# Rescheduling the second layer norm, the output projection and the expert bias within each round of a five-engine graph-transformer pipeline

A Trainium2 kernel in raw Bass, reviewed for correctness before it was run.

## The reference

~~~python
import numpy as np
import jax
import jax.numpy as jnp
def _softmax(x, axis=-1):
    return jax.nn.softmax(x, axis=axis)
def _gelu(x):
    return jax.nn.gelu(x, approximate=True)
def _silu(x):
    return jax.nn.silu(x)
def _sigmoid(x):
    return jax.nn.sigmoid(x)
def _layernorm(x, axis=-1, eps=1e-05):
    m = jnp.mean(x, axis=axis, keepdims=True)
    v = jnp.var(x, axis=axis, keepdims=True)
    return (x - m) / jnp.sqrt(v + eps)
def _scatter_add(tgt, idx, src, axis=0):
    return tgt.at[idx].add(src)
def _segment_sum(src, seg, n):
    return jax.ops.segment_sum(src, seg, n)
kernel_name = 'mk_adj_ffn_d1_adj_r2_5cd2df'
def setup_inputs(seed: int=0):
    np.random.seed(seed)
    _w = jnp.asarray
    def _rec_inputs():
        import jax
        import jax.numpy as jnp
        _gk = jax.random.key(seed)
        x = -0.0005207 + 1.001 * jax.random.normal(jax.random.fold_in(_gk, 1), (8, 1024, 128), jnp.float32)
        _a = jax.random.bernoulli(jax.random.fold_in(_gk, 2), 0.015625, (1024, 1024))
        _a = jnp.logical_or(_a, jnp.swapaxes(_a, -1, -2))
        _a = jnp.logical_or(_a, jnp.eye(1024, dtype=bool))
        adj = _a.astype(jnp.int32)
        return (x, adj)
    x, adj = _rec_inputs()
    def _L0_gnn_setup():
        import jax, jax.numpy as jnp
        import numpy as np
        import math
        CHUNK = 128
        NUM_HEADS = 4
        EPS = 1e-05
        key = jax.random.key(seed)
        ks = jax.random.split(key, 12)
        B, N, F = (4, 1024, 128)
        x = jax.random.normal(ks[0], (B, N, F), dtype=jnp.float32)
        adj_matrix = jax.random.randint(ks[1], (N, N), 0, 2, dtype=jnp.int32)
        s = 1.0 / math.sqrt(F)
        Wq = jax.random.normal(ks[2], (F, F), dtype=jnp.float32) * s
        bq = jnp.zeros((F,), dtype=jnp.float32)
        Wk = jax.random.normal(ks[3], (F, F), dtype=jnp.float32) * s
        bk = jnp.zeros((F,), dtype=jnp.float32)
        Wv = jax.random.normal(ks[4], (F, F), dtype=jnp.float32) * s
        bv = jnp.zeros((F,), dtype=jnp.float32)
        Wo = jax.random.normal(ks[5], (F, F), dtype=jnp.float32) * s
        bo = jnp.zeros((F,), dtype=jnp.float32)
        gamma = jnp.ones((F,), dtype=jnp.float32)
        beta = jnp.zeros((F,), dtype=jnp.float32)
        return {'x': x, 'adj_matrix': adj_matrix, 'Wq': Wq, 'bq': bq, 'Wk': Wk, 'bk': bk, 'Wv': Wv, 'bv': bv, 'Wo': Wo, 'bo': bo, 'gamma': gamma, 'beta': beta}
    _L0_gnn_all = _L0_gnn_setup()
    _L0_gnn_in = {k: v for k, v in _L0_gnn_all.items() if k in ('Wq', 'bq', 'Wk', 'bk', 'Wv', 'bv', 'Wo', 'bo', 'gamma', 'beta')}
    del _L0_gnn_all
    def _L0_ffn_setup():
        import jax, jax.numpy as jnp
        import numpy as np
        B, S, D, E, H, K = (4, 2048, 128, 8, 256, 2)
        key = jax.random.key(seed)
        ks = jax.random.split(key, 6)
        x = jax.random.normal(ks[0], (B, S, D), jnp.float32)
        Wg = jax.random.normal(ks[1], (D, E), jnp.float32) * 0.02
        bg = jnp.zeros((E,), jnp.float32)
        W1 = jax.random.normal(ks[2], (E, D, H), jnp.float32) * 0.02
        b1 = jnp.zeros((E, H), jnp.float32)
        W2 = jax.random.normal(ks[3], (E, H, D), jnp.float32) * 0.02
        b2 = jnp.zeros((E, D), jnp.float32)
        return {'x': x, 'Wg': Wg, 'bg': bg, 'W1': W1, 'b1': b1, 'W2': W2, 'b2': b2}
    _L0_ffn_all = _L0_ffn_setup()
    _L0_ffn_in = {k: v for k, v in _L0_ffn_all.items() if k in ('Wg', 'bg', 'W1', 'b1', 'W2', 'b2')}
    del _L0_ffn_all
    return {'x': x, 'adj': adj, 'L0_gnn_Wq': _L0_gnn_in['Wq'], 'L0_gnn_bq': _L0_gnn_in['bq'], 'L0_gnn_Wk': _L0_gnn_in['Wk'], 'L0_gnn_bk': _L0_gnn_in['bk'], 'L0_gnn_Wv': _L0_gnn_in['Wv'], 'L0_gnn_bv': _L0_gnn_in['bv'], 'L0_gnn_Wo': _L0_gnn_in['Wo'], 'L0_gnn_bo': _L0_gnn_in['bo'], 'L0_gnn_gamma': _L0_gnn_in['gamma'], 'L0_gnn_beta': _L0_gnn_in['beta'], 'L0_ffn_Wg': _L0_ffn_in['Wg'], 'L0_ffn_bg': _L0_ffn_in['bg'], 'L0_ffn_W1': _L0_ffn_in['W1'], 'L0_ffn_b1': _L0_ffn_in['b1'], 'L0_ffn_W2': _L0_ffn_in['W2'], 'L0_ffn_b2': _L0_ffn_in['b2']}
def reference(x, adj, L0_gnn_Wq, L0_gnn_bq, L0_gnn_Wk, L0_gnn_bk, L0_gnn_Wv, L0_gnn_bv, L0_gnn_Wo, L0_gnn_bo, L0_gnn_gamma, L0_gnn_beta, L0_ffn_Wg, L0_ffn_bg, L0_ffn_W1, L0_ffn_b1, L0_ffn_W2, L0_ffn_b2):
    import jax
    import jax.numpy as jnp
    def _L0_gnn_ref(x, adj_matrix, Wq, bq, Wk, bk, Wv, bv, Wo, bo, gamma, beta):
        import jax, jax.numpy as jnp
        import numpy as np
        import math
        CHUNK = 128
        NUM_HEADS = 4
        EPS = 1e-05
        B, N, Fin = x.shape
        H = NUM_HEADS
        Dout = Wq.shape[0]
        Dh = Dout // H
        Nc = N // CHUNK
        q = (x @ Wq.T + bq).reshape(B, N, H, Dh).transpose(0, 2, 1, 3)
        k = (x @ Wk.T + bk).reshape(B, N, H, Dh).transpose(0, 2, 1, 3)
        v = (x @ Wv.T + bv).reshape(B, N, H, Dh).transpose(0, 2, 1, 3)
        kc = k.reshape(B, H, Nc, CHUNK, Dh)
        vc = v.reshape(B, H, Nc, CHUNK, Dh)
        scores = jnp.einsum('bhnd,bhjcd->bhnjc', q, kc) / jnp.sqrt(jnp.asarray(Dh, dtype=q.dtype))
        scores = jnp.clip(scores, -10.0, 10.0)
        mask = adj_matrix.reshape(N, Nc, CHUNK)[None, None]
        scores = jnp.where(mask == 0, jnp.asarray(-10.0, scores.dtype), scores)
        attn = jax.nn.softmax(scores, axis=-1)
        ctx = jnp.einsum('bhnjc,bhjcd->bhnd', attn, vc)
        ctx = ctx.transpose(0, 2, 1, 3).reshape(B, N, Dout)
        out = ctx @ Wo.T + bo
        out = out + x
        mu = jnp.mean(out, axis=-1, keepdims=True)
        var = jnp.mean(jnp.square(out - mu), axis=-1, keepdims=True)
        out = (out - mu) * jax.lax.rsqrt(var + EPS) * gamma + beta
        return out
    def _L0_ffn_ref(x, Wg, bg, W1, b1, W2, b2):
        import jax, jax.numpy as jnp
        import numpy as np
        B, S, D, E, H, K = (4, 2048, 128, 8, 256, 2)
        Bv, Sv, Dv = x.shape
        gate_scores = x @ Wg + bg
        _, idx = jax.lax.top_k(gate_scores, K)
        mask = jax.nn.one_hot(idx, E, dtype=x.dtype).sum(axis=-2)
        xf = x.reshape(-1, Dv)
        mf = mask.reshape(-1, E)
        h = jax.nn.gelu(jnp.einsum('td,edh->teh', xf, W1) + b1[None], approximate=False)
        y = jnp.einsum('teh,ehd->ted', h, W2) + b2[None]
        out = jnp.einsum('ted,te->td', y, mf)
        return out.reshape(Bv, Sv, Dv)
    x = x + _L0_gnn_ref(_layernorm(x, axis=-1), adj, L0_gnn_Wq, L0_gnn_bq, L0_gnn_Wk, L0_gnn_bk, L0_gnn_Wv, L0_gnn_bv, L0_gnn_Wo, L0_gnn_bo, L0_gnn_gamma, L0_gnn_beta)
    x = x + _L0_ffn_ref(_layernorm(x, axis=-1), L0_ffn_Wg, L0_ffn_bg, L0_ffn_W1, L0_ffn_b1, L0_ffn_W2, L0_ffn_b2)
    return x
_drawn_inputs = setup_inputs
def setup_inputs(seed=0):
    import zlib
    import numpy as np
    out = dict(_drawn_inputs(seed))
    spreads = {'L0_gnn_bq': (0.0, 0.1),
     'L0_gnn_bk': (0.0, 2.0),
     'L0_gnn_bv': (0.0, 0.1),
     'L0_gnn_bo': (0.0, 0.279),
     'L0_gnn_gamma': (1.0, 0.2),
     'L0_gnn_beta': (0.0, 0.1),
     'L0_ffn_bg': (0.0, 0.1),
     'L0_ffn_b1': (0.0, 0.574),
     'L0_ffn_b2': (0.0, 0.1)}
    factors = {}
    for name, (base, spread) in spreads.items():
        noise = np.random.default_rng([zlib.crc32(name.encode()), seed]).standard_normal(out[name].shape)
        drawn = base * np.exp(spread * noise) if base else spread * noise
        out[name] = jnp.asarray(drawn.astype(out[name].dtype))
    for name, factor in factors.items():
        out[name] = (out[name] * factor).astype(out[name].dtype)
    return out
~~~

## The kernel before

This version passed the check below.

Parts that the change does not touch are left out, as marked.

~~~python
from contextlib import ExitStack
import numpy as np
import concourse.bass as bass
from concourse import mybir
F32 = mybir.dt.float32
F32R = mybir.dt.float32r
I32 = mybir.dt.int32
U32 = mybir.dt.uint32
ALU = mybir.AluOpType
ACT = mybir.ActivationFunctionType
P = 128
BATCH, SEQ, D = 8, 1024, 128
HEADS, DH = 4, 32
EXPERTS, HIDDEN = 8, 256
BLOCK = 512
TILES = BLOCK // P
BLOCKS = BATCH * SEQ // BLOCK
CHUNKS = SEQ // P
STEPS = CHUNKS * HEADS // 2
SQUARES = BLOCK // DH
SLICES = EXPERTS * HIDDEN // P
BURST = SLICES // 2
HALF = TILES
E_RING = 4
LN_EPS = 1e-5
SCORE_SCALE = 1.0 / float(np.sqrt(DH))
P_LOW = float(np.exp(np.float32(-10.0)))
P_HIGH = float(np.exp(np.float32(10.0)))
CONTEXT_LAG, TURN_LAG, SCALE_LAG = 3, 4, 5
BURST_BANK = (0, 1, 0, 1, 2, 0, 1, 2)
BURST_BEFORE = (None, None, 0, 1, None, 2, 3, 4)
Y_BANK = (0, 1, 0, 2) * 2
FIRST, LAST = -3, BLOCKS + 2
LOOP_FROM, LOOP_TO = 5, 12
SHARED = [(0, "xnT", 2), (1, "gate", -2), (2, "k", 2), (3, "maskT", -2), (4, "v", 2), (5, "b2", -2),
          (6, "q", 2), (9, "proj", -1), (15, "x2T", -1)]
AT = {name: at for at, name, _ in SHARED}
OFFSET = {name: d for _, name, d in SHARED}
class Round:
    def __init__(self, i, c):
        self.i, self.c = i, c
        self.loop = not isinstance(i, int)
        self.u = None if self.loop else 2 * i + c
    def lin(self, per, add):
        return 2 * per * self.i + (per * self.c + add)
# ... lines 46 to 51 left out
    def has_pair(self, s, d=0):
        return self.loop or 0 <= STEPS * self.u + s + d < STEPS * BLOCKS
    def chunk(self, s, lag):
        if (s - lag) % 2 or not self.has_pair(s, -lag):
            return None
        return (0 if s >= lag else -1), (s - lag) % STEPS // 2
    def upto(self, step, back=0):
        def count(u):
            return sum(1 for r in range(FIRST, u + 1) for at, _, d in SHARED
# ... lines 61 to 64 left out
        return self.lin(per, count(LOOP_FROM) - per * LOOP_FROM - per * back)
    def shared(self, name, back=0):
        return self.upto(AT[name], back)
def need(eng, sem, value):
# ... lines 69 to 79 left out
def graph_transformer_layer(nc, x, adjT, wqT, bq, wkT, bk, wvT, bv, woT, bo, gamma, beta,
                            wg, bg, w1, b1T, w2, b2, out):
    ctx = ExitStack()
    with ctx:
        def sb(name, shape, dt=F32):
            return ctx.enter_context(nc.sbuf_tensor(name, shape, dt))
        def sem(name):
            return ctx.enter_context(nc.semaphore(name))
# ... lines 88 to 93 left out
        scratch = nc.dram_tensor("xn_plus_bo_scratch", (BLOCKS, P, TILES, D), F32).ap()
# ... lines 95 to 120 left out
        ctx_sum = sb("ctx_sum", [P, 2, SQUARES, DH])
        x_in = sb("x_in", [P, TILES, D])
        xn = sb("xn", [P, TILES, D])
        xnbo = sb("xnbo", [P, TILES, D])
        xnT_hi = sb("xnT_hi", [P, BLOCK], F32R)
        xnT_lo = sb("xnT_lo", [P, BLOCK], F32R)
        q_hi = sb("q_hi", [P, BLOCK], F32R)
        q_lo = sb("q_lo", [P, BLOCK], F32R)
        k_hi = [sb(f"k_hi{k}", [P, BLOCK], F32R) for k in range(2)]
        k_lo = [sb(f"k_lo{k}", [P, BLOCK], F32R) for k in range(2)]
        v_new = [sb(f"v_new{k}", [P, HALF, D]) for k in range(2)]
        ctxT = sb("ctxT", [P, BLOCK])
        ctxT_hi = sb("ctxT_hi", [P, BLOCK], F32R)
        ctxT_lo = sb("ctxT_lo", [P, BLOCK], F32R)
        x_post = sb("x_post", [P, TILES, D])
        xnbo_post = sb("xnbo_post", [P, TILES, D])
        res = sb("res", [P, TILES, D])
        x2 = sb("x2", [P, TILES, D])
        xn2 = sb("xn2", [P, TILES, D])
        xn2T_hi = [sb(f"xn2T_hi{k}", [P, BLOCK], F32R) for k in range(2)]
        xn2T_lo = [sb(f"xn2T_lo{k}", [P, BLOCK], F32R) for k in range(2)]
        gates = sb("gates", [P, TILES, EXPERTS])
        best = sb("best", [P, TILES, 8])
        best_at = sb("best_at", [P, TILES, 8], U32)
        is_second = sb("is_second", [P, TILES, EXPERTS])
        gate_lo = sb("gate_lo", [P, TILES, EXPERTS])
        chosen = sb("chosen", [P, 2, TILES, EXPERTS])
        chosenT = sb("chosenT", [EXPERTS, BLOCK])
        hidden = sb("hidden", [P, BURST, BLOCK])
        y_part = sb("y_part", [P, 2, TILES, D])
        y_sum = sb("y_sum", [P, 2, TILES, D])
        primed = sb("primed", [P, 1])
        def bank(name):
            return ctx.enter_context(nc.psum_tensor(name, [P, BLOCK], F32))
# ... lines 155 to 158 left out
        shared_ps = bank("shared_ps")
        hidden_ps = [bank("hidden_ps0"), bank("hidden_ps1"), shared_ps]
        expert_ps = [hidden_ps[0], hidden_ps[1], y_ps]
        consts_loaded = sem("consts_loaded")
        adj_loaded = sem("adj_loaded")
# ... lines 164 to 179 left out
        ctxT_split = sem("ctxT_split")
        shared_filled = sem("shared_filled")
        shared_drained = sem("shared_drained")
        hi_ready = {n: sem(f"hi_ready_{n}") for n in ("xnT", "q", "k", "ctxT", "x2T")}
        x_loaded = sem("x_loaded")
        post_loaded = sem2("post_loaded")
        xnbo_stored = sem2("xnbo_stored")
# ... lines 187 to 189 left out
        y_stored = sem2("y_stored")
        ln = {}
        for n in ("first", "second", "third"):
            ln[n] = dict(stats=sb(f"ln_stats_{n}", [P, TILES, 6]), mv=sb(f"ln_mv_{n}", [P, TILES, 2]),
                         rstd=sb(f"ln_rstd_{n}", [P, TILES]), s_stats=sem(f"ln_stats_ready_{n}"),
                         s_mv=sem(f"ln_mv_ready_{n}"), s_eps=sem(f"ln_eps_added_{n}"),
                         s_rstd=sem(f"ln_rstd_ready_{n}"), s_out=sem(f"ln_out_ready_{n}"))
        xnbo_ready = sem("xnbo_ready")
        x_beta_ready = sem("x_beta_ready")
        res_ready = sem("res_ready")
        res_scaled = sem("res_scaled")
        x2_ready = sem("x2_ready")
        gates_ready = sem("gates_ready")
        gate_lo_ready = sem("gate_lo_ready")
        best_ready = sem("best_ready")
        best_at_ready = sem("best_at_ready")
        ranks_ready = sem("ranks_ready")
        chosen_ready = sem("chosen_ready")
        hidden_pre = sem("hidden_pre")
        hidden_ready = sem("hidden_ready")
        hidden_used = sem("hidden_used")
        table_primed = sem("table_primed")
# ... lines 212 to 216 left out
        W_Q, W_K, W_V, W_O = range(4)
        KEYS = HALF * P
        block = ctx.enter_context(nc.Block())
        @block.sync
        def _(sp):
            def load(dst, src):
                sp.dma_start(dst, src).then_inc(consts_loaded, 16)
            def row(ap, n):
                return ap.rearrange("(a n) -> a n", a=1).to_broadcast([P, n])
# ... lines 226 to 240 left out
            def body(u):
# ... lines 242 to 265 left out
                if u.has(3):
                    need(sp, ln["first"]["s_out"], u.lin(1, 3))
                    sp.dma_start(x_in[:], x_blocks[u.lin(1, 3)]).then_inc(x_loaded, 16)
                if u.has(-1):
                    need(sp, x2_ready, u.lin(1, -1))
                    need(sp, xnbo_stored[u.par(-1)], u.twos(-1, 16))
                    sp.dma_start(x_post[:], x_blocks[u.lin(1, -1)]).then_inc(post_loaded[u.par(-1)], 16)
                    sp.dma_start(xnbo_post[:], scratch[u.lin(1, -1)]).then_inc(post_loaded[u.par(-1)], 16)
                if u.has(1) and not u.par(1):
                    copy_kv()
                if u.has(-3):
                    need(sp, y_added, u.lin(EXPERTS, -2 * EXPERTS))
                    sp.dma_start(out_blocks[u.lin(1, -3)], y_sum[:, u.par(-3), :, :]).then_inc(y_stored[u.par(-3)], 16)
                if u.has(3):
                    need(sp, xnbo_ready, u.lin(1, 4))
                    sp.dma_start(scratch[u.lin(1, 3)], xnbo[:]).then_inc(xnbo_stored[u.par(3)], 16)
            rounds(sp, body)
            for k in range(2):
                sp.wait_ge(y_stored[k], 16 * BLOCKS // 2)
                sp.wait_ge(xnbo_stored[k], 16 * BLOCKS // 2)
        @block.tensor
        def _(pe):
            def fill(name, u, emit):
                need(pe, shared_drained, u.shared(name) + (-1))
                if name in ("xnT", "gate") and u.has(-3):
                    need(pe, hidden_ready, u.lin(SLICES, -2 * SLICES))
                if name in ("proj", "x2T") and u.has(-2):
                    need(pe, hidden_ready, u.lin(SLICES, BURST - 2 * SLICES))
                emit().then_inc(shared_filled, 1)
            def transposes(src):
                for t in range(TILES):
                    last = pe.transpose(shared_ps[:, t * P:(t + 1) * P], src[:, t, :], ident[:])
                return last
            def three(dst, l_hi, l_lo, r_hi, r_lo):
                pe.matmul(dst, l_hi, r_hi, start=True, stop=False)
                pe.matmul(dst, l_hi, r_lo, start=False, stop=False)
                return pe.matmul(dst, l_lo, r_hi, start=False, stop=True)
            def shared_use(name, u):
                if name == "xnT":
                    need(pe, ln["first"]["s_out"], u.lin(1, 3))
                    fill(name, u, lambda: transposes(xn))
                elif name in ("q", "k"):
                    w = W_Q if name == "q" else W_K
                    if name == "k":
                        need(pe, weights_split, 1)
                    fill(name, u, lambda: three(shared_ps[:], w_hi[:, w, :], w_lo[:, w, :], xnT_hi[:], xnT_lo[:]))
                elif name == "v":
                    def emit():
                        for t in range(TILES):
                            cols = slice(t * P, (t + 1) * P)
                            last = three(shared_ps[:, cols], xnT_hi[:, cols], xnT_lo[:, cols],
                                         w_hi[:, W_V, :], w_lo[:, W_V, :])
                        return last
                    fill(name, u, emit)
                elif name == "proj":
                    need(pe, ctxT_split, u.lin(1, 0))
                    def emit():
                        for t in range(TILES):
                            cols = slice(t * P, (t + 1) * P)
                            last = three(shared_ps[:, cols], ctxT_hi[:, cols], ctxT_lo[:, cols],
                                         w_hi[:, W_O, :], w_lo[:, W_O, :])
                        return last
                    fill(name, u, emit)
                elif name == "x2T":
                    need(pe, ln["third"]["s_out"], u.lin(1, 0))
                    fill(name, u, lambda: transposes(xn2))
                elif name == "gate":
                    def emit():
                        b = u.par(-2)
                        for t in range(TILES):
                            cols = slice(t * P, (t + 1) * P)
                            dst = shared_ps[:, 2 * t * EXPERTS:2 * (t + 1) * EXPERTS]
                            both = wg_hi_lo[:].rearrange("p a e -> p (a e)")
                            pe.matmul(dst, xn2T_hi[b][:, cols], both, start=True, stop=False)
                            last = pe.matmul(dst, xn2T_lo[b][:, cols], both, start=False, stop=True)
                        return last
                    fill(name, u, emit)
                elif name == "maskT":
                    need(pe, chosen_ready, u.lin(1, -1))
                    def emit():
                        for t in range(TILES):
                            last = pe.transpose(shared_ps[0:EXPERTS, t * P:(t + 1) * P],
                                                chosen[:, u.par(-2), t, :], ident[:])
                        return last
                    fill(name, u, emit)
                elif name == "b2":
                    def emit():
                        for t in range(TILES):
                            last = pe.matmul(shared_ps[:, t * P:(t + 1) * P], chosenT[:, t * P:(t + 1) * P],
                                             b2_sb[:], start=True, stop=True)
                        return last
                    fill(name, u, emit)
            def scores(u, s, hh):
# ... lines 359 to 366 left out
                pe.matmul(scores_ps[hh][:], k_stack[:, h, j * P:(j + 1) * P], q_stack[u.par()][:, h, :],
                          start=True, stop=True).then_inc(score_ready, 1)
            def context(u, rnd, j):
                if j == 0 and u.par(rnd) == 0:
                    pe.wait_ge(v_copied[0], u.twos(rnd, 16))
# ... lines 372 to 374 left out
                need(pe, ctx_turned, u.lin(CHUNKS, CHUNKS * rnd + j))
                for dst, weights in ((ctx_ps, v_sb), (z_ps, None)):
                    for h in range(HEADS):
                        rows_of = slice(DH * h, DH * (h + 1))
                        left = ones[:] if weights is None else weights[:, j, rows_of]
                        last = pe.matmul(dst[rows_of, :], left, probs[:, (2 * j + h // 2) % E_RING, h % 2, :],
                                         start=True, stop=True)
                last.then_inc(ctx_ready, 1)
            def first_products(u, k0):
                b = u.par(-2)
                if k0 == 0:
                    need(pe, shared_drained, u.shared("x2T", back=1))
                for k in range(BURST):
                    if BURST_BEFORE[k] is not None:
                        need(pe, hidden_ready, u.lin(SLICES, k0 + BURST_BEFORE[k] + 1 - 2 * SLICES))
                    elif BURST_BANK[k] == 2:
                        need(pe, shared_drained, u.upto(BURST - 1 if k0 == 0 else STEPS - 1))
                    else:
                        need(pe, y_masked, u.lin(EXPERTS, k0 // 2 - BURST_BANK[k] - 1 - 2 * EXPERTS))
                    cols = slice((k0 + k) * P, (k0 + k + 1) * P)
                    three(hidden_ps[BURST_BANK[k]][:], w1_hi[:, cols], w1_lo[:, cols], xn2T_hi[b][:], xn2T_lo[b][:])\
                        .then_inc(hidden_pre, 1)
            def second_product(u, k, back):
                need(pe, hidden_ready, u.lin(SLICES, k + 1 - back * SLICES))
                e = k // 2
                ps = expert_ps[Y_BANK[e]]
                if k % 2 == 0 and e % 4 >= 2:
                    need(pe, y_masked, u.lin(EXPERTS, (e - 1 if e % 4 == 2 else e - 3) - back * EXPERTS))
                elif k % 2 == 0:
                    need(pe, hidden_ready, u.lin(SLICES, (k // BURST + 1) * BURST - back * SLICES))
                for t in range(TILES):
                    last = pe.matmul(ps[:, t * P:(t + 1) * P], hidden[:, k % BURST, t * P:(t + 1) * P],
                                     w2_sb[:, k, :], start=(k % 2 == 0 and t == 0),
                                     stop=(k % 2 == 1 and t == TILES - 1), skip_group_check=True)
                last.then_inc(hidden_used, 1)
            pe.wait_ge(pool_consts, 2)
            def body(u):
                for s in range(STEPS):
                    if u.has_pair(s):
                        scores(u, s, 0)
                        scores(u, s, 1)
                    due = u.chunk(s, CONTEXT_LAG)
                    if due is not None:
                        context(u, *due)
                    if s < BURST and u.has(-3):
                        second_product(u, BURST + s, 3)
                    if s >= BURST and u.has(-2):
                        second_product(u, s - BURST, 2)
                    for at, name, d in SHARED:
                        if at == s and u.has(d):
                            shared_use(name, u)
                    if s in (BURST - 1, STEPS - 1) and u.has(-2):
                        first_products(u, 0 if s < BURST else BURST)
            rounds(pe, body)
        @block.scalar
        def _(act):
            act.wait_ge(consts_loaded, 16 * 16)
            def hi_part(u, name, dst, free, bias=None):
                need(act, shared_filled, u.shared(name))
                for s_, v_ in free:
                    need(act, s_, v_)
                if bias is None:
                    ins = nc.scalar.activation(dst, shared_ps[:], ACT.Copy)
                else:
                    ins = nc.scalar.activation(dst, shared_ps[:], ACT.Identity, bias=bias)
                ins.then_inc(hi_ready[name], 1)
            def gelu(u, k0):
                for k in range(k0, k0 + BURST):
                    need(act, hidden_pre, u.lin(SLICES, k + 1 - 2 * SLICES))
                    need(act, hidden_used, u.lin(SLICES, k + 1 - BURST - 2 * SLICES))
                    nc.scalar.activation(hidden[:, k % BURST, :], hidden_ps[BURST_BANK[k % BURST]][:], ACT.Gelu,
                                         bias=b1_sb[:, k:k + 1]).then_inc(hidden_ready, 1)
            def prime_gelu(u, k0):
                n = u.lin(2, (1 if k0 == 0 else 2) - 4)
                need(act, table_primed, n - 1 if isinstance(n, int) else n + (-1))
                nc.scalar.activation(primed[:], b1_sb[:, 0:1], ACT.Gelu).then_inc(table_primed, 1)
            def mask_expert(u, e, back):
                need(act, hidden_used, u.lin(SLICES, 2 * e + 2 - back * SLICES))
                need(act, y_added, u.lin(EXPERTS, e - 1 - back * EXPERTS))
                need(act, chosen_ready, u.lin(1, 1 - back))
                for t in range(TILES):
                    last = nc.scalar.activation(y_part[:, e % 2, t, :],
                                                expert_ps[Y_BANK[e]][:, t * P:(t + 1) * P], ACT.Copy,
                                                scale=chosen[:, u.par(-back), t, e:e + 1])
                last.then_inc(y_masked, 1)
            def body(u):
                for s in range(STEPS):
# ... lines 462 to 470 left out
                    if s % 2 == 0 and s >= 10 and u.has(-2):
                        mask_expert(u, (s - 10) // 2, 2)
                    if s in (BURST - 1, STEPS - 1) and u.has(-2):
                        prime_gelu(u, 0 if s < BURST else BURST)
                    if s == 5 and u.has(-1):
                        if u.has(-2):
                            need(act, shared_filled, u.shared("proj", back=1))
                        need(act, ctxT_ready, u.lin(1, 0))
                        nc.scalar.activation(ctxT_hi[:], ctxT[:], ACT.Copy).then_inc(hi_ready["ctxT"], 1)
                    for at, name, d in SHARED:
                        if at != s or not u.has(d):
                            continue
                        b = u.par(d)
                        if name == "xnT":
                            hi_part(u, name, xnT_hi[:], [(shared_filled, u.shared("q", back=1) if u.has(1) else 0)])
                        elif name == "q":
                            hi_part(u, name, q_hi[:], [(q_copied, u.lin(256, 256 * d))], bq_sb[:, 0:1])
                        elif name == "k":
                            hi_part(u, name, k_hi[b][:], [(k_copied[b], u.twos(d - 2, 256))], bk_sb[:, 0:1])
                        elif name == "x2T":
                            hi_part(u, name, xn2T_hi[b][:], [(hidden_pre, u.lin(SLICES, -2 * SLICES))])
                    if s in (BURST - 1, STEPS - 1) and u.has(-2):
                        gelu(u, 0 if s < BURST else BURST)
            rounds(act, body)
        @block.vector
        def _(dve):
            def filled(u, name):
                need(dve, shared_filled, u.shared(name))
            def lo_part(u, name, dst, hi, bias=None):
                need(dve, hi_ready[name], u.lin(1, OFFSET[name] + 1))
                if bias is None:
                    ins = dve.tensor_tensor(dst, shared_ps[:], hi.bitcast(F32), ALU.subtract)
                else:
                    ins = dve.scalar_tensor_tensor(out=dst, in0=shared_ps[:], scalar=bias, in1=hi.bitcast(F32),
                                                   op0=ALU.add, op1=ALU.subtract)
                ins.then_inc(shared_drained, 1)
            def statistics(l, src, count):
                for t in range(TILES):
                    last = dve.bn_stats(l["stats"][:, t, :], src[:, t, :])
                last.then_inc(l["s_stats"], 1)
                need_apart(dve, l["s_stats"], count)
                for t in range(TILES):
                    last = dve.bn_aggr(l["mv"][:, t, :], l["stats"][:, t, :])
                last.then_inc(l["s_mv"], 1)
            def normalise(l, dst, src, count):
                dve.wait_ge(l["s_rstd"], count)
                for t in range(TILES):
                    last = dve.tensor_scalar(dst[:, t, :], src[:, t, :], l["mv"][:, t, 0:1], l["rstd"][:, t:t + 1],
                                             ALU.subtract, ALU.mult)
                last.then_inc(l["s_out"], 1)
            stage = probs[:].rearrange("p a b c -> p (a b c)")
            dve.wait_ge(consts_loaded, 16 * 16)
# ... lines 523 to 530 left out
            def mask_chunk(j):
                dve.wait_ge(adj_loaded, 16 * CHUNKS)
                dve.tensor_scalar(top[:, j, :], top_i[:, j, :], 0.0, P_HIGH, ALU.not_equal, ALU.mult).then_inc(top_raw, 1)
                dve.wait_ge(top_raw, j + 1)
                dve.tensor_scalar(top[:, j, :], top[:, j, :], P_LOW, None, ALU.max).then_inc(top_ready, 1)
            def probabilities(u, s):
                back = s - 1
# ... lines 538 to 556 left out
            def scale(u, rnd, j):
# ... lines 558 to 562 left out
                need(dve, z_inverted, u.lin(CHUNKS, CHUNKS * rnd + j + 1))
                dve.tensor_tensor(dst, ctx_part[:, j % 2, :, :], z_inv[:].to_broadcast([P, SQUARES, DH]), ALU.mult)\
                    .then_inc(ctx_scaled, 1)
            def drain(u, name):
                ps3 = shared_ps[:].rearrange("p (t d) -> p t d", t=TILES)
                if name == "xnT":
                    lo_part(u, name, xnT_lo[:], xnT_hi[:])
                elif name == "q":
                    lo_part(u, name, q_lo[:], q_hi[:], bq_sb[:, 0:1])
                elif name == "k":
                    b = u.par(2)
                    lo_part(u, name, k_lo[b][:], k_hi[b][:], bk_sb[:, 0:1])
                elif name == "v":
                    b = u.par(2)
                    filled(u, name)
                    need(dve, v_copied[b], u.twos(0, 16))
                    dve.tensor_tensor(v_new[b][:], ps3, bv_row, ALU.add).then_inc(shared_drained, 1)
                elif name == "proj":
                    filled(u, name)
                    need(dve, post_loaded[u.par(-1)], u.twos(-1, 32))
                    need(dve, x2_ready, u.lin(1, -1))
                    dve.tensor_tensor(res[:], ps3, xnbo_post[:], ALU.add).then_inc(shared_drained, 1)
                    dve.wait_ge(shared_drained, u.shared(name))
                    statistics(ln["second"], res, u.lin(1, 0))
                elif name == "x2T":
                    b = u.par(-1)
                    lo_part(u, name, xn2T_lo[b][:], xn2T_hi[b][:])
                elif name == "gate":
                    filled(u, name)
                    n = u.lin(1, -1)
                    g = shared_ps[:, 0:2 * TILES * EXPERTS].rearrange("p (t a e) -> p t a e", a=2, e=EXPERTS)
                    dve.tensor_tensor(gate_lo[:], g[:, :, 1, :], bg_row[:].to_broadcast([P, TILES, EXPERTS]), ALU.add)\
                        .then_inc(gate_lo_ready, 1)
                    need(dve, gate_lo_ready, n)
                    dve.tensor_tensor(gates[:], g[:, :, 0, :], gate_lo[:], ALU.add).then_inc(shared_drained, 1)
                    need_apart(dve, shared_drained, u.shared(name))
                    for t in range(TILES):
                        last = dve.max(best[:, t, :], gates[:, t, :])
                    last.then_inc(best_ready, 1)
                    need_apart(dve, best_ready, n)
                    for t in range(TILES):
                        last = dve.max_index(best_at[:, t, :], best[:, t, :], gates[:, t, :])
                    last.then_inc(best_at_ready, 1)
                    dve.wait_ge(best_at_ready, n)
                    no = expert_no[:].to_broadcast([P, TILES, EXPERTS])
# ... lines 608 to 613 left out
                elif name == "maskT":
                    filled(u, name)
                    dve.tensor_copy(chosenT[:], shared_ps[0:EXPERTS, :]).then_inc(shared_drained, 1)
                elif name == "b2":
                    filled(u, name)
                    need(dve, y_stored[u.par(-2)], u.twos(-4, 16))
                    dve.tensor_tensor(y_sum[:, u.par(-2), :, :], ps3, x2[:], ALU.add).then_inc(shared_drained, 1)
            dve.wait_ge(pool_consts, 2)
            def body(u):
                for s in range(STEPS):
                    if not u.loop and u.u == 0 and s % 2 == 0:
                        mask_chunk(s // 2)
                    if u.has_pair(s, -1):
                        probabilities(u, s)
                    for at, name, d in SHARED:
                        if at == s - 1 and u.has(d):
                            drain(u, name)
                        if at == STEPS - 1 and s == 0 and u.has(d - 1):
                            drain(previous(u), name)
                    due = u.chunk(s, TURN_LAG)
                    if due is not None:
                        turn(u, *due)
                        invert_sums(u, *due)
                    due = u.chunk(s, SCALE_LAG)
                    if due is not None:
                        scale(u, *due)
                    if s == 5 and u.has(-1):
                        need(dve, ctxT_split, u.lin(1, -1))
                        need(dve, ctx_added, u.lin(CHUNKS - 1, 0))
                        dve.transpose(ctxT[:], ctx_sum[:, u.par(-1), :, :].rearrange("p a b -> p (a b)"))\
                            .then_inc(ctxT_ready, 1)
                    if s == 7 and u.has(-1):
                        need(dve, hi_ready["ctxT"], u.lin(1, 0))
                        dve.tensor_tensor(ctxT_lo[:], ctxT[:], ctxT_hi[:].bitcast(F32), ALU.subtract)\
                            .then_inc(ctxT_split, 1)
                    if s == 11 and u.has(-1):
                        normalise(ln["second"], res, res, u.lin(1, 0))
                    if s == 12 and u.has(3):
                        need(dve, x_loaded, u.lin(16, 64))
                        statistics(ln["first"], x_in, u.lin(1, 4))
                    if s == 13 and u.has(-1):
                        need(dve, x2_ready, u.lin(1, 0))
                        statistics(ln["third"], x2, u.lin(1, 0))
                    if s == 14 and u.has(-1):
                        need(dve, shared_filled, u.shared("x2T", back=1) if u.has(-2) else 0)
                        normalise(ln["third"], xn2, x2, u.lin(1, 0))
                    if s == 15 and u.has(3):
                        need(dve, shared_filled, u.shared("xnT") if u.has(2) else 0)
                        need(dve, xnbo_ready, u.lin(1, 3))
                        normalise(ln["first"], xn, x_in, u.lin(1, 4))
            def previous(u):
                return Round(u.i, u.c - 1)
            rounds(dve, body)
        @block.gpsimd
        def _(pool):
            nc.gpsimd.memset(ident[:], 0.0).then_inc(ident_zeroed, 1)
            nc.gpsimd.memset(minus_half[:], -0.5)
            nc.gpsimd.memset(ones[:], 1.0)
            pool.wait_ge(ident_zeroed, 1)
            nc.gpsimd.affine_select(out=ident[:], in_=ident[:], compare_op=ALU.not_equal, fill=1.0, base=0,
                                    pattern=[[-1, P]], channel_multiplier=1).then_inc(pool_consts, 1)
            for e in range(EXPERTS):
                last = nc.gpsimd.memset(expert_no[:, :, e:e + 1], float(e))
            last.then_inc(pool_consts, 1)
            pool.wait_ge(consts_loaded, 16 * 16)
            pool.wait_ge(pool_consts, 2)
            def root(l, count):
                need_apart(pool, l["s_mv"], count)
                nc.gpsimd.tensor_scalar(l["rstd"][:], l["mv"][:, :, 1], LN_EPS, None, ALU.add).then_inc(l["s_eps"], 1)
                pool.wait_ge(l["s_eps"], count)
                nc.gpsimd.tensor_tensor(l["rstd"][:], l["rstd"][:], minus_half[:], ALU.pow).then_inc(l["s_rstd"], 1)
            def add_context(u, rnd, j):
                need(pool, ctx_scaled, u.lin(CHUNKS, CHUNKS * rnd + j + 1))
                need(pool, ctx_added, u.lin(CHUNKS - 1, (CHUNKS - 1) * rnd + j - 1))
                dst = ctx_sum[:, u.par(rnd), :, :]
                nc.gpsimd.tensor_tensor(dst, dst, ctx_part[:, j % 2, :, :], ALU.add).then_inc(ctx_added, 1)
            def add_expert(u, e, back):
                need(pool, y_masked, u.lin(EXPERTS, e + 1 - back * EXPERTS))
                need(pool, y_added, u.lin(EXPERTS, e - back * EXPERTS))
                dst = y_sum[:, u.par(-back), :, :]
                nc.gpsimd.tensor_tensor(dst, dst, y_part[:, e % 2, :, :], ALU.add).then_inc(y_added, 1)
            def body(u):
                for s in range(STEPS):
                    due = u.chunk(s, SCALE_LAG)
                    if due is not None and due[1] > 0:
                        add_context(u, *due)
                    if s % 2 == 0 and s <= 8 and u.has(-3):
                        add_expert(u, 3 + s // 2, 3)
                    if s % 2 == 0 and s >= 10 and u.has(-2):
                        add_expert(u, (s - 10) // 2, 2)
                    if s == 5 and u.has(-1):
                        need(pool, post_loaded[u.par(-1)], u.twos(-1, 32))
                        nc.gpsimd.tensor_tensor(x_post[:], x_post[:], beta_row, ALU.add).then_inc(x_beta_ready, 1)
                    if s == 10 and u.has(-1):
                        root(ln["second"], u.lin(1, 0))
                    if s == 11 and u.has(-1):
                        need(pool, ln["second"]["s_out"], u.lin(1, 0))
                        nc.gpsimd.tensor_tensor(res[:], res[:], gamma_row, ALU.mult).then_inc(res_scaled, 1)
                        need(pool, res_scaled, u.lin(1, 0))
                        need(pool, x_beta_ready, u.lin(1, 0))
                        if u.has(-2):
                            need(pool, shared_drained, u.shared("b2"))
                        nc.gpsimd.tensor_tensor(x2[:], res[:], x_post[:], ALU.add).then_inc(x2_ready, 1)
                    if s == 12 and u.has(3):
                        root(ln["first"], u.lin(1, 4))
                    if s == 13 and u.has(-1):
                        root(ln["third"], u.lin(1, 0))
                    if s == 15 and u.has(3):
                        need(pool, ln["first"]["s_out"], u.lin(1, 4))
                        need(pool, xnbo_stored[u.par(2)], u.twos(2, 16))
                        nc.gpsimd.tensor_tensor(xnbo[:], xn[:], bo_row, ALU.add).then_inc(xnbo_ready, 1)
            rounds(pool, body)
def kernel(x, adj, L0_gnn_Wq, L0_gnn_bq, L0_gnn_Wk, L0_gnn_bk, L0_gnn_Wv, L0_gnn_bv, L0_gnn_Wo, L0_gnn_bo,
           L0_gnn_gamma, L0_gnn_beta, L0_ffn_Wg, L0_ffn_bg, L0_ffn_W1, L0_ffn_b1, L0_ffn_W2, L0_ffn_b2):
    import concourse.bacc as bacc
    from concourse.bass_utils import run_bass_kernel_spmd
    laid = dict(x=x, adjT=np.asarray(adj).T, wqT=np.asarray(L0_gnn_Wq).T, bq=L0_gnn_bq,
                wkT=np.asarray(L0_gnn_Wk).T, bk=L0_gnn_bk, wvT=np.asarray(L0_gnn_Wv).T, bv=L0_gnn_bv,
                woT=np.asarray(L0_gnn_Wo).T, bo=L0_gnn_bo, gamma=L0_gnn_gamma, beta=L0_gnn_beta,
                wg=L0_ffn_Wg, bg=L0_ffn_bg, w1=L0_ffn_W1,
                b1T=np.asarray(L0_ffn_b1).reshape(SLICES, P).T, w2=L0_ffn_W2, b2=L0_ffn_b2)
    nc = bacc.Bacc("TRN2", target_bir_lowering=False, num_devices=1)
    arrays, args = {}, []
    for name, value in laid.items():
        a = np.ascontiguousarray(value)
        arrays[f"in_{name}"] = a
        args.append(nc.dram_tensor(f"in_{name}", a.shape, mybir.dt.from_np(a.dtype), kind="ExternalInput").ap())
    out = nc.dram_tensor("out", (BATCH, SEQ, D), F32, kind="ExternalOutput").ap()
# ... lines 742 to 745 left out
~~~

## The change

The change reorders the nine users of the shared PSUM bank in a round. The transpose of the second normalised activation moves to step 1 of the next round, the projection moves ahead of the first hidden burst, and the expert bias follows that burst. The split transposed activation then lives within one round, so `xn2T_hi` and `xn2T_lo` need only one buffer each. The layer norms are gathered at steps 0 and 8, and at steps 1 and 9 TensorE issues the context product before the scores so that it has work during those blocks.

~~~diff
--- before.py
+++ after.py
@@ -31,10 +31,10 @@
 BURST_BEFORE = (None, None, 0, 1, None, 2, 3, 4)
 Y_BANK = (0, 1, 0, 2) * 2
 FIRST, LAST = -3, BLOCKS + 2
 LOOP_FROM, LOOP_TO = 5, 12
-SHARED = [(0, "xnT", 2), (1, "gate", -2), (2, "k", 2), (3, "maskT", -2), (4, "v", 2), (5, "b2", -2),
-          (6, "q", 2), (9, "proj", -1), (15, "x2T", -1)]
+SHARED = [(0, "xnT", 2), (1, "x2T", -2), (2, "k", 2), (3, "gate", -2), (4, "v", 2), (5, "maskT", -2),
+          (6, "q", 2), (7, "proj", -1), (9, "b2", -2)]
 AT = {name: at for at, name, _ in SHARED}
 OFFSET = {name: d for _, name, d in SHARED}
 class Round:
     def __init__(self, i, c):
@@ -136,10 +136,10 @@
         xnbo_post = sb("xnbo_post", [P, TILES, D])
         res = sb("res", [P, TILES, D])
         x2 = sb("x2", [P, TILES, D])
         xn2 = sb("xn2", [P, TILES, D])
-        xn2T_hi = [sb(f"xn2T_hi{k}", [P, BLOCK], F32R) for k in range(2)]
-        xn2T_lo = [sb(f"xn2T_lo{k}", [P, BLOCK], F32R) for k in range(2)]
+        xn2T_hi = sb("xn2T_hi", [P, BLOCK], F32R)
+        xn2T_lo = sb("xn2T_lo", [P, BLOCK], F32R)
         gates = sb("gates", [P, TILES, EXPERTS])
         best = sb("best", [P, TILES, 8])
         best_at = sb("best_at", [P, TILES, 8], U32)
         is_second = sb("is_second", [P, TILES, EXPERTS])
@@ -198,9 +198,8 @@
         x_beta_ready = sem("x_beta_ready")
         res_ready = sem("res_ready")
         res_scaled = sem("res_scaled")
         x2_ready = sem("x2_ready")
-        gates_ready = sem("gates_ready")
         gate_lo_ready = sem("gate_lo_ready")
         best_ready = sem("best_ready")
         best_at_ready = sem("best_at_ready")
         ranks_ready = sem("ranks_ready")
@@ -286,11 +285,11 @@
         @block.tensor
         def _(pe):
             def fill(name, u, emit):
                 need(pe, shared_drained, u.shared(name) + (-1))
-                if name in ("xnT", "gate") and u.has(-3):
+                if name in ("xnT", "x2T") and u.has(-3):
                     need(pe, hidden_ready, u.lin(SLICES, -2 * SLICES))
-                if name in ("proj", "x2T") and u.has(-2):
+                if name == "b2":
                     need(pe, hidden_ready, u.lin(SLICES, BURST - 2 * SLICES))
                 emit().then_inc(shared_filled, 1)
             def transposes(src):
                 for t in range(TILES):
@@ -326,19 +325,18 @@
                                          w_hi[:, W_O, :], w_lo[:, W_O, :])
                         return last
                     fill(name, u, emit)
                 elif name == "x2T":
-                    need(pe, ln["third"]["s_out"], u.lin(1, 0))
+                    need(pe, ln["third"]["s_out"], u.lin(1, -1))
                     fill(name, u, lambda: transposes(xn2))
                 elif name == "gate":
                     def emit():
-                        b = u.par(-2)
                         for t in range(TILES):
                             cols = slice(t * P, (t + 1) * P)
                             dst = shared_ps[:, 2 * t * EXPERTS:2 * (t + 1) * EXPERTS]
                             both = wg_hi_lo[:].rearrange("p a e -> p (a e)")
-                            pe.matmul(dst, xn2T_hi[b][:, cols], both, start=True, stop=False)
-                            last = pe.matmul(dst, xn2T_lo[b][:, cols], both, start=False, stop=True)
+                            pe.matmul(dst, xn2T_hi[:, cols], both, start=True, stop=False)
+                            last = pe.matmul(dst, xn2T_lo[:, cols], both, start=False, stop=True)
                         return last
                     fill(name, u, emit)
                 elif name == "maskT":
                     need(pe, chosen_ready, u.lin(1, -1))
@@ -380,20 +378,17 @@
                         last = pe.matmul(dst[rows_of, :], left, probs[:, (2 * j + h // 2) % E_RING, h % 2, :],
                                          start=True, stop=True)
                 last.then_inc(ctx_ready, 1)
             def first_products(u, k0):
-                b = u.par(-2)
-                if k0 == 0:
-                    need(pe, shared_drained, u.shared("x2T", back=1))
                 for k in range(BURST):
                     if BURST_BEFORE[k] is not None:
                         need(pe, hidden_ready, u.lin(SLICES, k0 + BURST_BEFORE[k] + 1 - 2 * SLICES))
                     elif BURST_BANK[k] == 2:
                         need(pe, shared_drained, u.upto(BURST - 1 if k0 == 0 else STEPS - 1))
                     else:
                         need(pe, y_masked, u.lin(EXPERTS, k0 // 2 - BURST_BANK[k] - 1 - 2 * EXPERTS))
                     cols = slice((k0 + k) * P, (k0 + k + 1) * P)
-                    three(hidden_ps[BURST_BANK[k]][:], w1_hi[:, cols], w1_lo[:, cols], xn2T_hi[b][:], xn2T_lo[b][:])\
+                    three(hidden_ps[BURST_BANK[k]][:], w1_hi[:, cols], w1_lo[:, cols], xn2T_hi[:], xn2T_lo[:])\
                         .then_inc(hidden_pre, 1)
             def second_product(u, k, back):
                 need(pe, hidden_ready, u.lin(SLICES, k + 1 - back * SLICES))
                 e = k // 2
@@ -409,13 +404,16 @@
                 last.then_inc(hidden_used, 1)
             pe.wait_ge(pool_consts, 2)
             def body(u):
                 for s in range(STEPS):
+                    due = u.chunk(s, CONTEXT_LAG)
+                    context_first = s in (1, BURST + 1) and u.has(-2)
+                    if due is not None and context_first:
+                        context(u, *due)
                     if u.has_pair(s):
                         scores(u, s, 0)
                         scores(u, s, 1)
-                    due = u.chunk(s, CONTEXT_LAG)
-                    if due is not None:
+                    if due is not None and not context_first:
                         context(u, *due)
                     if s < BURST and u.has(-3):
                         second_product(u, BURST + s, 3)
                     if s >= BURST and u.has(-2):
@@ -487,9 +485,9 @@
                             hi_part(u, name, q_hi[:], [(q_copied, u.lin(256, 256 * d))], bq_sb[:, 0:1])
                         elif name == "k":
                             hi_part(u, name, k_hi[b][:], [(k_copied[b], u.twos(d - 2, 256))], bk_sb[:, 0:1])
                         elif name == "x2T":
-                            hi_part(u, name, xn2T_hi[b][:], [(hidden_pre, u.lin(SLICES, -2 * SLICES))])
+                            hi_part(u, name, xn2T_hi[:], [(hidden_pre, u.lin(SLICES, -2 * SLICES))])
                     if s in (BURST - 1, STEPS - 1) and u.has(-2):
                         gelu(u, 0 if s < BURST else BURST)
             rounds(act, body)
         @block.vector
@@ -581,13 +579,10 @@
                     filled(u, name)
                     need(dve, post_loaded[u.par(-1)], u.twos(-1, 32))
                     need(dve, x2_ready, u.lin(1, -1))
                     dve.tensor_tensor(res[:], ps3, xnbo_post[:], ALU.add).then_inc(shared_drained, 1)
-                    dve.wait_ge(shared_drained, u.shared(name))
-                    statistics(ln["second"], res, u.lin(1, 0))
                 elif name == "x2T":
-                    b = u.par(-1)
-                    lo_part(u, name, xn2T_lo[b][:], xn2T_hi[b][:])
+                    lo_part(u, name, xn2T_lo[:], xn2T_hi[:])
                 elif name == "gate":
                     filled(u, name)
                     n = u.lin(1, -1)
                     g = shared_ps[:, 0:2 * TILES * EXPERTS].rearrange("p (t a e) -> p t a e", a=2, e=EXPERTS)
@@ -636,32 +631,35 @@
                         invert_sums(u, *due)
                     due = u.chunk(s, SCALE_LAG)
                     if due is not None:
                         scale(u, *due)
-                    if s == 5 and u.has(-1):
+                    if s == 4 and u.has(-1):
                         need(dve, ctxT_split, u.lin(1, -1))
                         need(dve, ctx_added, u.lin(CHUNKS - 1, 0))
                         dve.transpose(ctxT[:], ctx_sum[:, u.par(-1), :, :].rearrange("p a b -> p (a b)"))\
                             .then_inc(ctxT_ready, 1)
-                    if s == 7 and u.has(-1):
+                    if s == 6 and u.has(-1):
                         need(dve, hi_ready["ctxT"], u.lin(1, 0))
                         dve.tensor_tensor(ctxT_lo[:], ctxT[:], ctxT_hi[:].bitcast(F32), ALU.subtract)\
                             .then_inc(ctxT_split, 1)
-                    if s == 11 and u.has(-1):
-                        normalise(ln["second"], res, res, u.lin(1, 0))
-                    if s == 12 and u.has(3):
-                        need(dve, x_loaded, u.lin(16, 64))
-                        statistics(ln["first"], x_in, u.lin(1, 4))
-                    if s == 13 and u.has(-1):
-                        need(dve, x2_ready, u.lin(1, 0))
-                        statistics(ln["third"], x2, u.lin(1, 0))
-                    if s == 14 and u.has(-1):
-                        need(dve, shared_filled, u.shared("x2T", back=1) if u.has(-2) else 0)
-                        normalise(ln["third"], xn2, x2, u.lin(1, 0))
-                    if s == 15 and u.has(3):
-                        need(dve, shared_filled, u.shared("xnT") if u.has(2) else 0)
-                        need(dve, xnbo_ready, u.lin(1, 3))
-                        normalise(ln["first"], xn, x_in, u.lin(1, 4))
+                    if s == 0 and u.has(-2):
+                        need(dve, x2_ready, u.lin(1, -1))
+                        statistics(ln["third"], x2, u.lin(1, -1))
+                        need(dve, shared_filled, u.shared("x2T", back=1) if u.has(-3) else 0)
+                        normalise(ln["third"], xn2, x2, u.lin(1, -1))
+                    if s == 8:
+                        if u.has(-1):
+                            dve.wait_ge(shared_drained, u.shared("proj"))
+                            statistics(ln["second"], res, u.lin(1, 0))
+                        if u.has(3):
+                            need(dve, x_loaded, u.lin(16, 64))
+                            statistics(ln["first"], x_in, u.lin(1, 4))
+                        if u.has(-1):
+                            normalise(ln["second"], res, res, u.lin(1, 0))
+                        if u.has(3):
+                            need(dve, shared_filled, u.shared("xnT") if u.has(2) else 0)
+                            need(dve, xnbo_ready, u.lin(1, 3))
+                            normalise(ln["first"], xn, x_in, u.lin(1, 4))
             def previous(u):
                 return Round(u.i, u.c - 1)
             rounds(dve, body)
         @block.gpsimd
@@ -703,23 +701,25 @@
                         add_expert(u, (s - 10) // 2, 2)
                     if s == 5 and u.has(-1):
                         need(pool, post_loaded[u.par(-1)], u.twos(-1, 32))
                         nc.gpsimd.tensor_tensor(x_post[:], x_post[:], beta_row, ALU.add).then_inc(x_beta_ready, 1)
-                    if s == 10 and u.has(-1):
-                        root(ln["second"], u.lin(1, 0))
-                    if s == 11 and u.has(-1):
+                    if s == 0 and u.has(-2):
+                        root(ln["third"], u.lin(1, -1))
+                    if s == 8:
+                        if u.has(-1):
+                            root(ln["second"], u.lin(1, 0))
+                        if u.has(3):
+                            root(ln["first"], u.lin(1, 4))
+                    if s == 9 and u.has(-1):
                         need(pool, ln["second"]["s_out"], u.lin(1, 0))
                         nc.gpsimd.tensor_tensor(res[:], res[:], gamma_row, ALU.mult).then_inc(res_scaled, 1)
+                    if s == 11 and u.has(-1):
                         need(pool, res_scaled, u.lin(1, 0))
                         need(pool, x_beta_ready, u.lin(1, 0))
                         if u.has(-2):
                             need(pool, shared_drained, u.shared("b2"))
                         nc.gpsimd.tensor_tensor(x2[:], res[:], x_post[:], ALU.add).then_inc(x2_ready, 1)
-                    if s == 12 and u.has(3):
-                        root(ln["first"], u.lin(1, 4))
-                    if s == 13 and u.has(-1):
-                        root(ln["third"], u.lin(1, 0))
-                    if s == 15 and u.has(3):
+                    if s == 10 and u.has(3):
                         need(pool, ln["first"]["s_out"], u.lin(1, 4))
                         need(pool, xnbo_stored[u.par(2)], u.twos(2, 16))
                         nc.gpsimd.tensor_tensor(xnbo[:], xn[:], bo_row, ALU.add).then_inc(xnbo_ready, 1)
             rounds(pool, body)
~~~

## The check

The check is the build for the chip, then a run in the instruction-level simulator with its race detector on. The run must end, and the outputs must be finite and agree with the reference within bounds. The ways it can end:

A. it passes
B. a data race: two accesses to the same memory (SBUF, PSUM or DRAM) that nothing orders, a PSUM bank conflict among them
C. a semaphore race: a wait that different increments can meet, or an increment or clear that is not ordered with a wait and can change what the wait sees
D. deadlock or hang: instructions wait on each other for ever, whether the build finds the cycle, the simulator stops, or the run times out
E. NaN or inf turns up in an output or on the way
F. wrong values: finite, but they differ from the reference by more than the check allows
G. a read of memory that was never written or still holds another tile's data, or an access out of bounds
H. the build refuses the kernel: no space, an operand or instruction that the hardware rules do not allow, or a check of the builder such as low-precision accumulation
I. the chip stops the program with an error

## The review, before the run

Each engine runs its own stream, so every edge must come from a semaphore. Below, u is the round, and block u-2 is the FFN block.

**Shared bank.**
- `proj` (step 7) is issued before `first_products(u, 0)`. Slice 4 of that burst waits `u.upto(BURST - 1)`, which now counts `proj`. Safe.
- `b2` (step 9) waits `hidden_ready` >= 16(u-2)+8, the whole first burst. Safe.
- After the second burst the first fill is `xnT`, or `x2T` in late rounds. Both wait 16(u-2). Safe.

**Single-buffered xn2T.**
- ACT overwrites `xn2T_hi` after `hidden_pre` >= 16(u-2), so every product up to block u-3 is done. DVE's low part follows through `hi_ready`. Safe.
- The removed `shared_drained` wait in `first_products` is covered, because the `gate` fill already waits for the `x2T` drain on PE.

**Layer norms.**
- Third: `x2_ready` >= u-1 comes from Pool step 11 of round u-1. `xn2` is protected by `u.shared("x2T", back=1)`. Counts match.
- First: at u = -3 the count is 1 and `x_loaded` is 16. Next round's `xnT` waits 1. Counts match.
- Second: `res` is rewritten only after `x2_ready` >= u-1.
- `x2` is overwritten after `need(pool, shared_drained, u.shared("b2"))`. Safe.

**Deadlock.**
- DVE step 0 waits for Pool's root, which sits behind `add_expert(u, 3, 3)`. That needs ACT's step-0 mask, hence PE's step-0 scores. None of these needs DVE past its step-0 LN block.
- At step 8, DVE drains `proj` and turns chunk 2 before the LN block. PE's burst and ACT's gelus can therefore finish, ACT can mask expert 7, and Pool can reach its roots.
- DVE step 4 needs `ctx_added` >= 7u, which Pool supplies at step 3.
- `context` at steps 1 and 9 needs only probabilities and turns that DVE issues before its LN blocks. No cycle found.

**y_sum: the place that deserves the least trust.** The `b2` drain initialises it on DVE: `dve.tensor_tensor(y_sum[:, u.par(-2), :, :], ps3, x2[:], ALU.add)`. Pool's `add_expert(u, 0, 2)` then reads and writes the same bytes at step 10. That function waits only `y_masked` >= 8(u-2)+1 and `y_added` >= 8(u-2). Neither is raised by the `b2` drain.

Before the change the order was transitive. `b2` was filled at step 5, and PE waited for its drain before the `q` fill, or at the latest in the step-7 burst. Only then did PE issue `second_product(u, 0, 2)` and `second_product(u, 1, 2)` at steps 8 and 9. `hidden_used`, ACT's mask, `y_masked` and Pool's add all inherited that edge.

Now `b2` is filled at step 9, after `second_product(u, 1, 2)` in the same PE step, and DVE drains it at step 10. Take u = 2, block 0:
- ACT's `mask_expert(u, 0, 2)` needs `hidden_used` >= 2, which PE raises before it issues `b2`, plus `chosen_ready` >= 1 from the step-4 gate drain.
- Pool needs `y_masked` >= 1 and a trivial `y_added` >= 0.
- Pool's latest waits on DVE before this are `ctx_scaled` (step 9) and the second norm's `s_out` (step 8). Both precede the `b2` drain.
- PE next waits on that drain in the step-15 burst.
- Pool waits for `b2` only at step 11, before `x2`, so expert 1 at step 12 is covered and expert 0 is not.

So DVE's write and Pool's read-modify-write of `y_sum` are unordered. If Pool wins, it reads never-written or old bytes and expert 0's contribution is overwritten. If DVE wins, the numbers are right, but a detector that follows semaphore edges still reports the pair. `add_expert` needs a wait on `u.shared("b2")` at e = 0.

Layouts, operand dtypes and arithmetic are unchanged. The dropped `gates_ready` has no visible user.

Chances: A 6%, B 83%, C 1%, D 4%, E 1%, F 2%, G 2%, H 1%, I 0%.

Forecast: B

## The result

The version failed with a data race.

~~~text
RaceCondition: Single-core race (core 0)
READ(y_sum) without proper synchronization with prior op WRITE(y_sum) which is DVE instruction #290, but this READ is only synchronized with DVE instructions through #288.
Prior Instruction I-7596 : DVE TensorTensor wait:S[shared_filled]>=26 out=[dt.float32@y_sum_set:[[1024, 128], [1, 512]]] in=[dt.float32@shared_ps_set:[[512, 128], [1, 512]], dt.float32@x2_set:[[512, 128], [1, 512]]] op=AluOpType.add  update:S[shared_drained]++1
Current Instruction I-9370 :  PL TensorTensor wait:S[y_masked]>=1 out=[dt.float32@y_sum_set:[[1024, 128], [1, 512]]] in=[dt.float32@y_sum_set:[[1024, 128], [1, 512]], dt.float32@y_part_set:[[1024, 128], [1, 512]]] op=AluOpType.add  update:S[y_added]++1
~~~

## The repair

A later version passed the same check. Against the failing version:

~~~diff
--- before.py
+++ after.py
@@ -682,18 +682,20 @@
                 nc.gpsimd.tensor_tensor(l["rstd"][:], l["rstd"][:], minus_half[:], ALU.pow).then_inc(l["s_rstd"], 1)
             def add_context(u, rnd, j):
                 need(pool, ctx_scaled, u.lin(CHUNKS, CHUNKS * rnd + j + 1))
                 need(pool, ctx_added, u.lin(CHUNKS - 1, (CHUNKS - 1) * rnd + j - 1))
                 dst = ctx_sum[:, u.par(rnd), :, :]
                 nc.gpsimd.tensor_tensor(dst, dst, ctx_part[:, j % 2, :, :], ALU.add).then_inc(ctx_added, 1)
             def add_expert(u, e, back):
                 need(pool, y_masked, u.lin(EXPERTS, e + 1 - back * EXPERTS))
                 need(pool, y_added, u.lin(EXPERTS, e - back * EXPERTS))
+                if e == 0:
+                    need(pool, shared_drained, u.shared("b2"))
                 dst = y_sum[:, u.par(-back), :, :]
                 nc.gpsimd.tensor_tensor(dst, dst, y_part[:, e % 2, :, :], ALU.add).then_inc(y_added, 1)
             def body(u):
                 for s in range(STEPS):
                     due = u.chunk(s, SCALE_LAG)
                     if due is not None and due[1] > 0:
                         add_context(u, *due)
                     if s % 2 == 0 and s <= 8 and u.has(-3):
                         add_expert(u, 3 + s // 2, 3)
~~~

## Why

The fault is an ordering edge that nothing states. The `b2` drain on DVE initialises one slot of `y_sum`: `dve.tensor_tensor(y_sum[:, u.par(-2), :, :], ps3, x2[:], ALU.add)`. Pool's `add_expert(u, 0, 2)` then reads and rewrites that slot. Its only waits are `y_masked` and `y_added`, and the `b2` drain raises neither.

**Which trip the message names.** The prior write waits `shared_filled` >= 26. Count the fills through `b2` of round 2. `xnT`, `k`, `v` and `q` (offset 2) run in rounds -2 to 2, which gives 20. `proj` (offset -1) runs in rounds 1 and 2, which gives 2. `x2T`, `gate`, `maskT` and `b2` (offset -2) run in round 2, which gives 4. The total is 26, so the write is the `b2` drain of round 2, block 0. The read waits `y_masked` >= 1. That is `u.lin(EXPERTS, e + 1 - back * EXPERTS)` at u = 2, e = 0, or 16 + 1 - 16. The `y_added` wait there is for 0 and orders nothing.

**Before the change.** `b2` was filled at step 5. In round 2 the `q` fill at step 6 waited for its drain through `need(pe, shared_drained, u.shared(name) + (-1))`. Only at steps 8 and 9 did PE issue the two second products of expert 0. Their `hidden_used`, then ACT's mask, then `y_masked`, carried the order from the drain to Pool. No line said so; the step numbers did.

**After the change.** `(9, "b2", -2)` puts the fill at step 9. In PE's body `second_product(u, s - BURST, 2)` comes before the loop over `SHARED`, so expert 0's second product is issued before the `b2` fill. DVE drains at step 10, because `at == s - 1`. PE's next wait on `shared_drained` is in the burst at step 15, and expert 0's second products do not wait for the drain by any other path. `y_masked` for expert 0 therefore no longer implies the drain, and Pool adds expert 0 at its own step 10. Pool's wait for `b2` stands at step 11, in front of `x2`. The detector reports that Pool is ordered after DVE instruction #288 while the write is #290.

**The repair** adds `need(pool, shared_drained, u.shared("b2"))` under `if e == 0:`. DVE drains the shared bank in list order and each drain raises `shared_drained` once. At u = 2 the value 26 is thus reached only when the `b2` drain has completed. Pool's later adds of the block follow the first one in program order and through `y_added`. This is a true dependency edge, so it cures the fault instead of silencing the check. It is the whole repair, and the step table stays as the change left it.

The wait at e = 0 also serves a round with block u-2 but no block u-1. There the step-11 wait sits under `u.has(-1)` and would be skipped. This reading depends on `has`, whose lines are left out, and the failing run stopped before such a round.

The evidence does not settle which DVE instruction #288 is, since the bodies of `probabilities` and `turn` are left out. The message calls DVE's write the prior instruction but gives no times.

## On a chip

It could do harm on a chip. The skill page "Trainium Architecture — The Big Picture" says the engines run in parallel and are ordered only by semaphores, so if Pool's add lands first, DVE's write of `b2` plus `x2` replaces expert 0's contribution and the output is wrong. If Pool reads the slot before that write and stores after it, `b2` plus `x2` is lost instead. Whether Pool would ever win on silicon depends on timing, which no run above shows.

## The review in hindsight

The review named the fault, the two instructions and the letter. The deciding step was following the old transitive edge, "`hidden_used`, ACT's mask, `y_masked` and Pool's add all inherited that edge", and then checking whether the new step numbers still carry it. Placing the step-9 second product ahead of the `b2` fill in PE's body settled that they do not. Its example, u = 2 with `y_masked` >= 1, is the trip the message shows, and the wait it proposed is the one that was added.

One statement is right for the worked round and for any round that has block u-1, but not for every round: "expert 1 at step 12 is covered". That cover is the step-11 wait, which stands under `if s == 11 and u.has(-1):`. In a tail round without block u-1 it would not run, so more than expert 0 would be exposed. The proposed wait at e = 0 closes that too.

## What to carry to other kernels

When a step moves in a hand-synchronised pipeline, list every buffer its consumer writes, and for each later user find the semaphore that orders the two. An edge may have been carried only by a third engine that happened to wait in between, and it can vanish without the wait that carried it being deleted. An in-place accumulation needs its first add to be ordered after the instruction that initialises the accumulator. A wait that comes after that add in program order does not protect it, nor does one under a condition in a round where that condition is false.
